# Scan loop of the SSM phase: state-times-C product and carry save moved from GpSimd to VectorE, scaled-input stage moved from ScalarE to GpSimd

A Trainium2 kernel in raw Bass, reviewed for correctness before it was run.

## The reference

~~~python
import numpy as np
import jax
import jax.numpy as jnp
def _softmax(x, axis=-1):
    return jax.nn.softmax(x, axis=axis)
def _gelu(x):
    return jax.nn.gelu(x, approximate=True)
def _silu(x):
    return jax.nn.silu(x)
def _sigmoid(x):
    return jax.nn.sigmoid(x)
def _layernorm(x, axis=-1, eps=1e-05):
    m = jnp.mean(x, axis=axis, keepdims=True)
    v = jnp.var(x, axis=axis, keepdims=True)
    return (x - m) / jnp.sqrt(v + eps)
def _scatter_add(tgt, idx, src, axis=0):
    return tgt.at[idx].add(src)
def _segment_sum(src, seg, n):
    return jax.ops.segment_sum(src, seg, n)
kernel_name = 'mk_cond_seq_d2_seqx_r4_8cc434'
def setup_inputs(seed: int=0):
    np.random.seed(seed)
    _w = jnp.asarray
    def _rec_inputs():
        import jax
        import jax.numpy as jnp
        _rk = jax.random.key(seed)
        x = -0.0002928 + 1 * jax.random.normal(jax.random.fold_in(_rk, 1), (2, 1024, 256), jnp.float32)
        _lenS = 1024 - jax.random.randint(jax.random.fold_in(_rk, 7), (2,), 0, max(1, 1024 // 4) + 1, jnp.int32)
        _lenS2 = 1024 - jax.random.randint(jax.random.fold_in(_rk, 8), (2,), 0, max(1, 1024 // 4) + 1, jnp.int32)
        cond_1024 = 0.000887014 + 1.03683 * jax.random.normal(jax.random.fold_in(_rk, 11), (2, 256), jnp.float32)
        _validS = jnp.arange(1024)[None, :] < _lenS[:, None]
        _validS2 = jnp.arange(1024)[None, :] < _lenS2[:, None]
        _causal = jnp.tril(jnp.ones((1024, 1024), dtype=bool))
        mask_BxS_ik0 = jnp.where(jnp.broadcast_to(_validS[:, :], (2, 1024)), 0, 1).astype(jnp.int32)
        return (x, cond_1024, mask_BxS_ik0)
    x, cond_1024, mask_BxS_ik0 = _rec_inputs()
    def _L0_cond_setup():
        import jax, jax.numpy as jnp
        import numpy as np
        B, L, D_MODEL, COND = (2, 512, 256, 256)
        D_STATE, EXPAND = (64, 2)
        D_INNER = EXPAND * D_MODEL
        MLP_H = 2 * D_MODEL
        EPS = 1e-05
        def _adaln(x, c, w, b):
            mod = (c @ w + b)[:, None, :]
            shift, scale, gate = jnp.split(mod, 3, axis=-1)
            mu = jnp.mean(x, axis=-1, keepdims=True)
            var = jnp.var(x, axis=-1, keepdims=True)
            normed = (x - mu) * jax.lax.rsqrt(var + EPS) * (1.0 + scale) + shift
            return (normed, gate)
        def _ssm(h, in_w, xproj_w, dt_bias, A_log, Dskip, out_w):
            xz = h @ in_w
            xs, z = jnp.split(xz, 2, axis=-1)
            xs = jax.nn.silu(xs)
            proj = xs @ xproj_w
            dt = jax.nn.softplus(proj[..., :D_INNER] + dt_bias)
            Bm = proj[..., D_INNER:D_INNER + D_STATE]
            Cm = proj[..., D_INNER + D_STATE:]
            A = -jnp.exp(A_log)
            def step(hst, ins):
                dt_t, B_t, C_t, x_t = ins
                dA = jnp.exp(dt_t[:, :, None] * A)
                hst = hst * dA + (dt_t * x_t)[:, :, None] * B_t[:, None, :]
                y_t = jnp.einsum('bds,bs->bd', hst, C_t)
                return (hst, y_t)
            tm = lambda a: jnp.swapaxes(a, 0, 1)
            h0 = jnp.zeros((h.shape[0], D_INNER, D_STATE), h.dtype)
            _, ys = jax.lax.scan(step, h0, (tm(dt), tm(Bm), tm(Cm), tm(xs)))
            y = jnp.swapaxes(ys, 0, 1) + xs * Dskip
            return y * jax.nn.silu(z) @ out_w
        key = jax.random.key(seed)
        ks = jax.random.split(key, 24)
        p = lambda i, shape, s=0.02: jax.random.normal(ks[i], shape, jnp.float32) * s
        inp = {'x': jax.random.normal(ks[0], (B, L, D_MODEL), jnp.float32), 'c': jax.random.normal(ks[1], (B, COND), jnp.float32), 'adaln_mamba_w': p(2, (COND, 3 * D_MODEL)), 'adaln_mamba_b': jnp.zeros((3 * D_MODEL,), jnp.float32), 'adaln_mlp_w': p(3, (COND, 3 * D_MODEL)), 'adaln_mlp_b': jnp.zeros((3 * D_MODEL,), jnp.float32), 'mlp_w1': p(4, (D_MODEL, MLP_H)), 'mlp_w2': p(5, (D_MODEL, MLP_H)), 'mlp_w3': p(6, (MLP_H, D_MODEL))}
        a_init = jnp.log(jnp.tile(jnp.arange(1, D_STATE + 1, dtype=jnp.float32), (D_INNER, 1)))
        for j, pre in enumerate(['fwd', 'bwd']):
            o = 7 + 6 * j
            inp[f'{pre}_in_w'] = p(o, (D_MODEL, 2 * D_INNER))
            inp[f'{pre}_xproj_w'] = p(o + 1, (D_INNER, D_INNER + 2 * D_STATE))
            inp[f'{pre}_dt_bias'] = jnp.zeros((D_INNER,), jnp.float32)
            inp[f'{pre}_A_log'] = a_init
            inp[f'{pre}_D'] = jnp.ones((D_INNER,), jnp.float32)
            inp[f'{pre}_out_w'] = p(o + 2, (D_INNER, D_MODEL))
        return inp
    _L0_cond_all = _L0_cond_setup()
    _L0_cond_in = {k: v for k, v in _L0_cond_all.items() if k in ('adaln_mamba_w', 'adaln_mamba_b', 'adaln_mlp_w', 'adaln_mlp_b', 'mlp_w1', 'mlp_w2', 'mlp_w3', 'fwd_in_w', 'fwd_xproj_w', 'fwd_dt_bias', 'fwd_A_log', 'fwd_D', 'fwd_out_w', 'bwd_in_w', 'bwd_xproj_w', 'bwd_dt_bias', 'bwd_A_log', 'bwd_D', 'bwd_out_w')}
    del _L0_cond_all
    def _L1_cond_setup():
        import jax, jax.numpy as jnp
        import numpy as np
        EMBED = 256
        HEADS = 16
        HEAD_DIM = EMBED // HEADS
        MLP = 4 * EMBED
        EPS = 1e-06
        def _adaln(x, c, norm_w, scale_w, scale_b, shift_w, shift_b):
            sc = jax.nn.silu(c)
            shift = sc @ shift_w.T + shift_b
            scale = jnp.clip(sc @ scale_w.T + scale_b + 1.0, 0.1, 10.0)
            norm = jnp.maximum(jnp.linalg.norm(x, axis=-1, keepdims=True) * x.shape[-1] ** (-0.5), EPS)
            h = x / norm * norm_w
            return h * scale[:, None, :] + shift[:, None, :]
        def _attention(x, attention_mask, qkv_w, proj_w, proj_b):
            B, N, C = x.shape
            qkv = (x @ qkv_w.T).reshape(B, N, 3, HEADS, HEAD_DIM)
            q = qkv[:, :, 0].transpose(0, 2, 1, 3)
            k = qkv[:, :, 1].transpose(0, 2, 1, 3)
            v = qkv[:, :, 2].transpose(0, 2, 1, 3)
            attn = jnp.einsum('bhnd,bhmd->bhnm', q, k) * HEAD_DIM ** (-0.5)
            mask = attention_mask[:, None, None, :]
            attn = jnp.where(mask == 0, -jnp.inf, attn)
            all_inf = jnp.all(attn == -jnp.inf, axis=-1, keepdims=True)
            attn = jnp.where(all_inf, 0.0, attn)
            p = jax.nn.softmax(attn, axis=-1)
            out = jnp.einsum('bhnm,bhmd->bhnd', p, v).transpose(0, 2, 1, 3).reshape(B, N, C)
            return out @ proj_w.T + proj_b
        def _mlp(x, w1, b1, w2, b2):
            h = x @ w1.T + b1
            x1, x2 = jnp.split(h, 2, axis=-1)
            return jax.nn.silu(x1) * x2 @ w2.T + b2
        key = jax.random.key(seed)
        ks = jax.random.split(key, 16)
        B, N, C = (2, 512, EMBED)
        x = jax.random.normal(ks[0], (B, N, C), dtype=jnp.float32)
        c = jax.random.normal(ks[1], (B, C), dtype=jnp.float32)
        attention_mask = jax.random.randint(ks[2], (B, N), 0, 2, dtype=jnp.int32)
        s = 0.02
        params = {'norm_w': jnp.ones((C,), jnp.float32), 'scale_w': s * jax.random.normal(ks[3], (C, C), jnp.float32), 'scale_b': s * jax.random.normal(ks[4], (C,), jnp.float32), 'shift_w': s * jax.random.normal(ks[5], (C, C), jnp.float32), 'shift_b': s * jax.random.normal(ks[6], (C,), jnp.float32), 'qkv_w': s * jax.random.normal(ks[7], (3 * C, C), jnp.float32), 'proj_w': s * jax.random.normal(ks[8], (C, C), jnp.float32), 'proj_b': s * jax.random.normal(ks[9], (C,), jnp.float32), 'mlp_w1': s * jax.random.normal(ks[10], (2 * MLP, C), jnp.float32), 'mlp_b1': s * jax.random.normal(ks[11], (2 * MLP,), jnp.float32), 'mlp_w2': s * jax.random.normal(ks[12], (C, MLP), jnp.float32), 'mlp_b2': s * jax.random.normal(ks[13], (C,), jnp.float32)}
        return {'x': x, 'c': c, 'attention_mask': attention_mask, **params}
    _L1_cond_all = _L1_cond_setup()
    _L1_cond_in = {k: v for k, v in _L1_cond_all.items() if k in ('norm_w', 'scale_w', 'scale_b', 'shift_w', 'shift_b', 'qkv_w', 'proj_w', 'proj_b', 'mlp_w1', 'mlp_b1', 'mlp_w2', 'mlp_b2')}
    del _L1_cond_all
    return {'x': x, 'cond_1024': cond_1024, 'mask_BxS_ik0': mask_BxS_ik0, 'L0_cond_adaln_mamba_w': _L0_cond_in['adaln_mamba_w'], 'L0_cond_adaln_mamba_b': _L0_cond_in['adaln_mamba_b'], 'L0_cond_adaln_mlp_w': _L0_cond_in['adaln_mlp_w'], 'L0_cond_adaln_mlp_b': _L0_cond_in['adaln_mlp_b'], 'L0_cond_mlp_w1': _L0_cond_in['mlp_w1'], 'L0_cond_mlp_w2': _L0_cond_in['mlp_w2'], 'L0_cond_mlp_w3': _L0_cond_in['mlp_w3'], 'L0_cond_fwd_in_w': _L0_cond_in['fwd_in_w'], 'L0_cond_fwd_xproj_w': _L0_cond_in['fwd_xproj_w'], 'L0_cond_fwd_dt_bias': _L0_cond_in['fwd_dt_bias'], 'L0_cond_fwd_A_log': _L0_cond_in['fwd_A_log'], 'L0_cond_fwd_D': _L0_cond_in['fwd_D'], 'L0_cond_fwd_out_w': _L0_cond_in['fwd_out_w'], 'L0_cond_bwd_in_w': _L0_cond_in['bwd_in_w'], 'L0_cond_bwd_xproj_w': _L0_cond_in['bwd_xproj_w'], 'L0_cond_bwd_dt_bias': _L0_cond_in['bwd_dt_bias'], 'L0_cond_bwd_A_log': _L0_cond_in['bwd_A_log'], 'L0_cond_bwd_D': _L0_cond_in['bwd_D'], 'L0_cond_bwd_out_w': _L0_cond_in['bwd_out_w'], 'L1_cond_norm_w': _L1_cond_in['norm_w'], 'L1_cond_scale_w': _L1_cond_in['scale_w'], 'L1_cond_scale_b': _L1_cond_in['scale_b'], 'L1_cond_shift_w': _L1_cond_in['shift_w'], 'L1_cond_shift_b': _L1_cond_in['shift_b'], 'L1_cond_qkv_w': _L1_cond_in['qkv_w'], 'L1_cond_proj_w': _L1_cond_in['proj_w'], 'L1_cond_proj_b': _L1_cond_in['proj_b'], 'L1_cond_mlp_w1': _L1_cond_in['mlp_w1'], 'L1_cond_mlp_b1': _L1_cond_in['mlp_b1'], 'L1_cond_mlp_w2': _L1_cond_in['mlp_w2'], 'L1_cond_mlp_b2': _L1_cond_in['mlp_b2']}
def reference(x, cond_1024, mask_BxS_ik0, L0_cond_adaln_mamba_w, L0_cond_adaln_mamba_b, L0_cond_adaln_mlp_w, L0_cond_adaln_mlp_b, L0_cond_mlp_w1, L0_cond_mlp_w2, L0_cond_mlp_w3, L0_cond_fwd_in_w, L0_cond_fwd_xproj_w, L0_cond_fwd_dt_bias, L0_cond_fwd_A_log, L0_cond_fwd_D, L0_cond_fwd_out_w, L0_cond_bwd_in_w, L0_cond_bwd_xproj_w, L0_cond_bwd_dt_bias, L0_cond_bwd_A_log, L0_cond_bwd_D, L0_cond_bwd_out_w, L1_cond_norm_w, L1_cond_scale_w, L1_cond_scale_b, L1_cond_shift_w, L1_cond_shift_b, L1_cond_qkv_w, L1_cond_proj_w, L1_cond_proj_b, L1_cond_mlp_w1, L1_cond_mlp_b1, L1_cond_mlp_w2, L1_cond_mlp_b2):
    import jax
    import jax.numpy as jnp
    def _L0_cond_ref(x, c, adaln_mamba_w, adaln_mamba_b, adaln_mlp_w, adaln_mlp_b, mlp_w1, mlp_w2, mlp_w3, fwd_in_w, fwd_xproj_w, fwd_dt_bias, fwd_A_log, fwd_D, fwd_out_w, bwd_in_w, bwd_xproj_w, bwd_dt_bias, bwd_A_log, bwd_D, bwd_out_w):
        import jax, jax.numpy as jnp
        import numpy as np
        B, L, D_MODEL, COND = (2, 512, 256, 256)
        D_STATE, EXPAND = (64, 2)
        D_INNER = EXPAND * D_MODEL
        MLP_H = 2 * D_MODEL
        EPS = 1e-05
        def _adaln(x, c, w, b):
            mod = (c @ w + b)[:, None, :]
            shift, scale, gate = jnp.split(mod, 3, axis=-1)
            mu = jnp.mean(x, axis=-1, keepdims=True)
            var = jnp.var(x, axis=-1, keepdims=True)
            normed = (x - mu) * jax.lax.rsqrt(var + EPS) * (1.0 + scale) + shift
            return (normed, gate)
        def _ssm(h, in_w, xproj_w, dt_bias, A_log, Dskip, out_w):
            xz = h @ in_w
            xs, z = jnp.split(xz, 2, axis=-1)
            xs = jax.nn.silu(xs)
            proj = xs @ xproj_w
            dt = jax.nn.softplus(proj[..., :D_INNER] + dt_bias)
            Bm = proj[..., D_INNER:D_INNER + D_STATE]
            Cm = proj[..., D_INNER + D_STATE:]
            A = -jnp.exp(A_log)
            def step(hst, ins):
                dt_t, B_t, C_t, x_t = ins
                dA = jnp.exp(dt_t[:, :, None] * A)
                hst = hst * dA + (dt_t * x_t)[:, :, None] * B_t[:, None, :]
                y_t = jnp.einsum('bds,bs->bd', hst, C_t)
                return (hst, y_t)
            tm = lambda a: jnp.swapaxes(a, 0, 1)
            h0 = jnp.zeros((h.shape[0], D_INNER, D_STATE), h.dtype)
            _, ys = jax.lax.scan(step, h0, (tm(dt), tm(Bm), tm(Cm), tm(xs)))
            y = jnp.swapaxes(ys, 0, 1) + xs * Dskip
            return y * jax.nn.silu(z) @ out_w
        h, gate = _adaln(x, c, adaln_mamba_w, adaln_mamba_b)
        h_fwd = _ssm(h, fwd_in_w, fwd_xproj_w, fwd_dt_bias, fwd_A_log, fwd_D, fwd_out_w)
        h_bwd = jnp.flip(_ssm(jnp.flip(h, 1), bwd_in_w, bwd_xproj_w, bwd_dt_bias, bwd_A_log, bwd_D, bwd_out_w), 1)
        x = x + gate * (h_fwd + h_bwd)
        h, gate = _adaln(x, c, adaln_mlp_w, adaln_mlp_b)
        mlp_out = jax.nn.silu(h @ mlp_w1) * (h @ mlp_w2) @ mlp_w3
        return x + gate * mlp_out
    def _L1_cond_ref(x, c, attention_mask, norm_w, scale_w, scale_b, shift_w, shift_b, qkv_w, proj_w, proj_b, mlp_w1, mlp_b1, mlp_w2, mlp_b2):
        import jax, jax.numpy as jnp
        import numpy as np
        EMBED = 256
        HEADS = 16
        HEAD_DIM = EMBED // HEADS
        MLP = 4 * EMBED
        EPS = 1e-06
        def _adaln(x, c, norm_w, scale_w, scale_b, shift_w, shift_b):
            sc = jax.nn.silu(c)
            shift = sc @ shift_w.T + shift_b
            scale = jnp.clip(sc @ scale_w.T + scale_b + 1.0, 0.1, 10.0)
            norm = jnp.maximum(jnp.linalg.norm(x, axis=-1, keepdims=True) * x.shape[-1] ** (-0.5), EPS)
            h = x / norm * norm_w
            return h * scale[:, None, :] + shift[:, None, :]
        def _attention(x, attention_mask, qkv_w, proj_w, proj_b):
            B, N, C = x.shape
            qkv = (x @ qkv_w.T).reshape(B, N, 3, HEADS, HEAD_DIM)
            q = qkv[:, :, 0].transpose(0, 2, 1, 3)
            k = qkv[:, :, 1].transpose(0, 2, 1, 3)
            v = qkv[:, :, 2].transpose(0, 2, 1, 3)
            attn = jnp.einsum('bhnd,bhmd->bhnm', q, k) * HEAD_DIM ** (-0.5)
            mask = attention_mask[:, None, None, :]
            attn = jnp.where(mask == 0, -jnp.inf, attn)
            all_inf = jnp.all(attn == -jnp.inf, axis=-1, keepdims=True)
            attn = jnp.where(all_inf, 0.0, attn)
            p = jax.nn.softmax(attn, axis=-1)
            out = jnp.einsum('bhnm,bhmd->bhnd', p, v).transpose(0, 2, 1, 3).reshape(B, N, C)
            return out @ proj_w.T + proj_b
        def _mlp(x, w1, b1, w2, b2):
            h = x @ w1.T + b1
            x1, x2 = jnp.split(h, 2, axis=-1)
            return jax.nn.silu(x1) * x2 @ w2.T + b2
        x = x + _attention(_adaln(x, c, norm_w, scale_w, scale_b, shift_w, shift_b), attention_mask, qkv_w, proj_w, proj_b)
        x = x + _mlp(_adaln(x, c, norm_w, scale_w, scale_b, shift_w, shift_b), mlp_w1, mlp_b1, mlp_w2, mlp_b2)
        return x
    x = _L0_cond_ref(x, cond_1024, L0_cond_adaln_mamba_w, L0_cond_adaln_mamba_b, L0_cond_adaln_mlp_w, L0_cond_adaln_mlp_b, L0_cond_mlp_w1, L0_cond_mlp_w2, L0_cond_mlp_w3, L0_cond_fwd_in_w, L0_cond_fwd_xproj_w, L0_cond_fwd_dt_bias, L0_cond_fwd_A_log, L0_cond_fwd_D, L0_cond_fwd_out_w, L0_cond_bwd_in_w, L0_cond_bwd_xproj_w, L0_cond_bwd_dt_bias, L0_cond_bwd_A_log, L0_cond_bwd_D, L0_cond_bwd_out_w)
    x = _L1_cond_ref(x, cond_1024, mask_BxS_ik0, L1_cond_norm_w, L1_cond_scale_w, L1_cond_scale_b, L1_cond_shift_w, L1_cond_shift_b, L1_cond_qkv_w, L1_cond_proj_w, L1_cond_proj_b, L1_cond_mlp_w1, L1_cond_mlp_b1, L1_cond_mlp_w2, L1_cond_mlp_b2)
    return x
_drawn_inputs = setup_inputs
def setup_inputs(seed=0):
    import zlib
    import numpy as np
    out = dict(_drawn_inputs(seed))
    spreads = {'L0_cond_adaln_mamba_b': (0.0, 0.1),
     'L0_cond_adaln_mlp_b': (0.0, 0.1),
     'L0_cond_fwd_dt_bias': (0.0, 0.1),
     'L0_cond_fwd_D': (1.0, 0.2),
     'L0_cond_bwd_dt_bias': (0.0, 0.1),
     'L0_cond_bwd_D': (1.0, 0.2),
     'L1_cond_norm_w': (1.0, 0.2)}
    factors = {}
    for name, (base, spread) in spreads.items():
        noise = np.random.default_rng([zlib.crc32(name.encode()), seed]).standard_normal(out[name].shape)
        drawn = base * np.exp(spread * noise) if base else spread * noise
        out[name] = jnp.asarray(drawn.astype(out[name].dtype))
    for name, factor in factors.items():
        out[name] = (out[name] * factor).astype(out[name].dtype)
    return out
~~~

## The kernel before

This version passed the check below.

Parts that the change does not touch are left out, as marked.

~~~python
import concourse.bass as bass
from concourse import mybir
from contextlib import ExitStack
P = 128
B, L, DM = 2, 1024, 256
DI, DS = 512, 64
HEADS, HD = 16, 16
HP = 32
MH0, MH1 = 512, 1024
C = DM // P
NI = DI // P
HALF = 512
HALVES = L // HALF
CHUNKS = B * HALVES
HG = HEADS // 4
QT = L // P
BIG = 1.0e30
PARTS = 3
Q_PARTS = (0, 0, 1, 0, 2, 1)
K_PARTS = (0, 1, 0, 2, 0, 1)
PLAIN = 6 * HD + 1
ROWS = PLAIN + PARTS
ONE_ROW = 6 * HD
LOADS = 16 * (12 + 1)
TWO_ONES = 1.0 + 2.0 ** -9 - 2.0 ** -16
BLOCK = 2 * QT
UNITS = 2 * B * HALVES
SCAN_TILES = UNITS * DS
STACKS = 3
SCORE_TILES = 4 * QT * HALVES
LEAD = 20
ROW_STEPS = (8, 10, 12, 14)
RECIP_STEPS = (6, 7, 9, 10)
SUMS_STEP = 4
U_TILES = SCAN_TILES * NI
U_BANKS = 3
RING = 3
PITCH = 3
SILU_STEP, SOFTPLUS_STEP, DTX_STEP = 29, 44, 46
SKIP_STEP = 50
BC_STORE_PAIR = 18
def build(nc, t):
    F32, I32, BF16 = mybir.dt.float32, mybir.dt.int32, mybir.dt.bfloat16
    ALU, ACT, AX = mybir.AluOpType, mybir.ActivationFunctionType, mybir.AxisListType
    ctx = ExitStack()
    with ctx:
        def sb(name, shape, dt=F32):
            return ctx.enter_context(nc.sbuf_tensor(name, shape, dt))
        def sem(name):
            return ctx.enter_context(nc.semaphore(name))
# ... lines 51 to 63 left out
        R_X, R_H, R_W = 0, 4096, 8192
        R_XS, R_DT, R_DTX, R_ZS = 13824, 17920, 22016, 26112
        R_DA, R_UH, R_C, R_UT, R_TMP = 30208, 34304, 40448, 42496, 46592
        R_BC = 42544
# ... lines 68 to 75 left out
        TB = HALF // P
# ... lines 77 to 87 left out
        R_PARTS, R_V, R_AW, R_MW = 16384, 22528, 30720, 34816
# ... lines 89 to 96 left out
        STACK_AT = (1, 0, 2)
# ... lines 98 to 103 left out
        NORM_AT = {"ln0": (24064, 28160), "ln1": (26112, 22016), "rms0": (26624, 28672), "rms1": (26624, 28672)}
# ... lines 105 to 139 left out
        psum = ctx.enter_context(nc.psum_tensor("psum", [P, 8, HALF], F32))
        qk_dram = nc.dram_tensor("qk_dram", [B, PARTS, 2, DM, L], BF16).ap()
        bc_dram = nc.dram_tensor("bc_dram", [UNITS, DS, HALF], F32).ap()
# ... lines 143 to 155 left out
        FREES = {"a": ("tile_free_act", 1), "d": ("tile_free_dve", 1), "x": ("x_updated", 1),
# ... lines 157 to 165 left out
        NORMS = ("ln0", "ln1", "rms0", "rms1")
        LATE_ORDER = [b * HALVES + half for d, b, _, half in map(unit, range(UNITS // 2, UNITS))]
        ORDER = {"ln0": list(range(CHUNKS)), "ln1": LATE_ORDER, "rms0": LATE_ORDER, "rms1": list(range(CHUNKS))}
        HIDDEN = {"ln1": MH0 // P, "rms1": MH1 // P}
# ... lines 170 to 176 left out
        START = steps("mean centre square sum std", "ln0", 0) + [("mods", 0)] + steps("scale", "ln0", 0)\
# ... lines 178 to 192 left out
        TURN = {u: {PITCH * k: step for k, step in enumerate(turns(u)) if step} for u in range(UNITS)}
# ... lines 194 to 231 left out
        QK_TILES = 2 * C * HALVES
        QK_ORDER = list(range(QK_TILES // 2, QK_TILES)) + list(range(QK_TILES // 2))
        LATE = [("out", UNITS - 1, c) for c in range(C)] + steps("mean centre square", "ln1", 3)\
# ... lines 235 to 251 left out
        END = [("proj", 0), ("proj", 1)] + steps("square sum std", "rms1", 0) + [("proj", 2)]\
# ... lines 253 to 261 left out
        def place_tiles(order, bank_of):
            for step in order:
# ... lines 264 to 276 left out
                if kind == "out":
                    d, b, hi, half = unit(at[0])
                    last_update[b * HALVES + half] = eaters.count("x")
                if kind == "down":
# ... lines 281 to 285 left out
        for u in range(UNITS):
            for st in range(DS):
                if pe_turn(u, st):
                    place_tiles([pe_turn(u, st)], lambda g: 4 + U_BANKS)
# ... lines 290 to 292 left out
        place_tiles(END, lambda g: 4 + g % 4)
        def eaten(g, who):
            return sum(e == who for e in eaters[:g + 1])
        def bank(g):
            return psum[:, banks[g], :]
        def free_bank(pe, was):
# ... lines 299 to 301 left out
            if kind == "u":
                pe.wait_ge(s["scan_done"], n + 1)
                return
            name, each = FREES[eaters[n]]
            pe.wait_ge(s[name], each * eaten(n, eaters[n]))
        def take(pe, g):
            free_bank(pe, before[g])
# ... lines 309 to 312 left out
        SIDE_BANKS = (5, 6, 7, 3)
        ALONE = SCORE_TILES + LEAD
        SIDE_FREES = {"scores": "scores_free", "rows_0": "rows_ready_0", "rows_1": "rows_ready_1",
# ... lines 316 to 320 left out
        BLOCKS = B * HG * HALVES
        ALL_SCORES = B * HG * SCORE_TILES
# ... lines 323 to 355 left out
        def tok(half):
            return slice(half * HALF, (half + 1) * HALF)
        def chunk(name, i):
            return divmod(ORDER[name][i], HALVES)
        block = ctx.enter_context(nc.Block())
        @block.sync
        def _(sp):
# ... lines 363 to 394 left out
            def store_c(u):
                sp.wait_ge(s["bc_rows_ready"], u + 1)
                sp.dma_start(bc_dram[u], bc_rows[DS:2 * DS, :]).then_inc(s["bc_out"], 16)
            store_c(0)
            for u in range(UNITS):
                sp.wait_ge(s["bc_out"], 16 * (u + 1))
                for pair in range(DS // 2):
                    p = u * DS // 2 + pair
                    if p >= 2:
                        sp.wait_ge(s["prod_done"], 4 * (p - 1))
                    src = bc_dram[u, pair * 2:pair * 2 + 2, :]
                    sp.dma_start(c_rows[:, p % 2], src.partition_broadcast(P)).then_inc(s[f"c_in_{p % 2}"], 16)
                    if pair == BC_STORE_PAIR and u < UNITS - 1:
                        store_c(u + 1)
# ... lines 409 to 437 left out
            for u in range(B * HG):
                b, hg = divmod(u, HG)
                if u == 1:
                    sp.wait_ge(s["x_updated"], eaten(first["down", "ln1", CHUNKS - 1, C - 1], "x"))
                    load(w_up1, kp(t["up1_w"], 0), "mlp1_in")
                    load(w_down1, kp(t["down1_w"], 0), "mlp1_in")
# ... lines 444 to 456 left out
                sp.dma_start(stack[u % STACKS][ONE_ROW:ONE_ROW + 1, 1],
                             mask_b[:, b:b + 1, :].to_broadcast([1, 4, L])).then_inc(s[f"stack_in_{u % STACKS}"], 16)
            for q in range(CHUNKS):
                b, half = chunk("rms1", q)
                sp.wait_ge(s["x_updated"], eaten(first["down", "rms1", q, C - 1], "x"))
                for c in range(C):
                    sp.dma_start(t["out"][b, c * P:(c + 1) * P, tok(half)], x[:, c, b, tok(half)])\
                      .then_inc(s["store_out"], 16)
            sp.wait_ge(s["store_out"], 16 * CHUNKS * C)
        @block.gpsimd
        def _(pool):
            pool.memset(ident[:, :], 0.0).then_inc(s["const_ready"], 1)
            pool.memset(sum_sel[:, :], 0.0).then_inc(s["const_ready"], 1)
            pool.memset(ones[:, :], 1.0).then_inc(s["const_ready"], 1)
            pool.memset(mean_w[:, :], 1.0 / DM).then_inc(s["const_ready"], 1)
            pool.memset(ident_b[:, :], 0.0).then_inc(s["const_ready"], 1)
            pool.memset(top_parts[:, :, :, :], 1.0).then_inc(s["const_ready"], 1)
            pool.memset(eps[:, :], 1e-5).then_inc(s["const_ready"], 1)
            pool.wait_ge(s["const_ready"], 7)
            pool.affine_select(out=ident[:, :], in_=ident[:, :], compare_op=ALU.not_equal, fill=1.0,
                               base=0, pattern=[[-1, P]], channel_multiplier=1).then_inc(s["const_ready"], 1)
            sel = sum_sel[:, :].rearrange("p (j e) -> p j e", e=HP)
            pool.affine_select(out=sel, in_=sel, compare_op=ALU.not_equal, fill=1.0, base=-HD,
                               pattern=[[-HP, 4], [0, HP]], channel_multiplier=1).then_inc(s["const_ready"], 1)
            pool.affine_select(out=ident_b[:, :], in_=ident_b[:, :], compare_op=ALU.not_equal, fill=1.0,
                               base=0, pattern=[[-1, P]], channel_multiplier=1).then_inc(s["const_ready"], 1)
            def make_dtx(u):
                pool.wait_ge(s["dt_ready"], u + 1)
                pool.tensor_tensor(tmp, dt_[:, u % 2], xs[:, u % 2], ALU.mult).then_inc(s["dtx_ready"], 1)
            make_dtx(0)
            for u in range(UNITS):
                d, b, hi, half = unit(u)
                for st in range(DS):
                    w = u * DS + st
                    p = w // 2
                    h_now = hs[:, w % RING]
                    if w % 2 == 0:
                        pool.wait_ge(s[f"c_in_{p % 2}"], 16 * (p // 2 + 1))
                    for k in range(2):
                        f = k * NI // 2
                        pool.wait_ge(s["scan_done"], NI * w + f + NI // 2)
                        if hi == 0:
                            pool.tensor_copy(carry[:, st, f:f + NI // 2], h_now[:, f:f + NI // 2, 0 if d else HALF - 1])\
                                .then_inc(s["carry_saved"], 1)
                            pool.wait_ge(s["carry_saved"], 2 * (DS * (d * B + b) + st) + k + 1)
                        c_row = c_rows[:, p % 2, w % 2].unsqueeze(1).to_broadcast([P, NI // 2, HALF])
                        pool.tensor_tensor(h_now[:, f:f + NI // 2], h_now[:, f:f + NI // 2], c_row, ALU.mult)\
                            .then_inc(s["prod_done"], 1)
                    if st == DTX_STEP and u < UNITS - 1:
                        make_dtx(u + 1)
            pool.wait_ge(s["reduce_done"], U_TILES)
            pool.memset(arena[:, R_AW + 1024:R_AW + 4096], 0.0).then_inc(s["pad_zero"], 1)
            pool.wait_ge(s["pad_zero"], 1)
            for at, name, count in ((STACK_AT[0], "x_updated", eaten(first["down", "ln1", 1, C - 1], "x")),
                                    (STACK_AT[1], "x_updated", eaten(first["down", "ln1", CHUNKS - 1, C - 1], "x")),
                                    (STACK_AT[2], "qk_out", 16 * 2 * PARTS * B)):
                pool.wait_ge(s[name], count)
                if at != STACK_AT[0]:
                    pool.wait_ge(s["ones_set"], STACK_AT.index(at))
                pool.memset(arena[ONE_ROW:ROWS, R_W + at * 4096:R_W + (at + 1) * 4096], TWO_ONES)\
                    .then_inc(s["ones_set"], 1)
            for v in range(BLOCKS):
                u, qh = divmod(v, HALVES)
                b, hg = divmod(u, HG)
                pool.wait_ge(s["recip_ready"], 4 * (v + 1))
                pool.tensor_tensor(attnT[b][:, hg, tok(qh)], attn_sb[:, 0], attn_sb[:, 1], ALU.mult)\
                    .then_inc(s["attn_ready"], 1)
        @block.scalar
        def _(act):
            def square(name, i):
                b, half = chunk(name, i)
                n = CHUNKS * NORMS.index(name) + i
                if name.startswith("ln"):
                    act.wait_ge(s["centred"], (n + 1) * C)
                else:
                    act.wait_ge(s["x_updated"], NEED[name, i])
                if i >= 2:
                    act.wait_ge(s["tile_full"], first["sum", name, i - 2] + 1)
                src = (h if name.startswith("ln") else x)[:, :, b, tok(half)]
                act.activation(sq[name][:, i % 2], src, ACT.Square).then_inc(s["squared"], 1)
            def std(name, i):
                g = first["sum", name, i]
                act.wait_ge(s["tile_full"], g + 1)
                act.activation(rstd[name][:, i], bank(g), ACT.Sqrt,
                               bias=(eps[:, 0:1] if name.startswith("ln") else 0.0))\
                   .then_inc(s["tile_free_act"], 1)
            act.wait_ge(s["cond_in"], 16)
            act.activation(cond_silu[:, :, :], cond[:, :, :], ACT.Silu).then_inc(s["cond_silu_ready"], 1)
            act.wait_ge(s["const_ready"], 10)
            def silu_path(out, g):
                act.wait_ge(s["tile_full"], g + 1)
                act.activation(out, bank(g), ACT.Silu).then_inc(s["tile_free_act"], 1)
            def raw_dt(u, f):
                g = first["dt", u, f]
# ... lines 551 to 555 left out
                act.activation(dt_[:, u % 2, f], bank(g), ACT.Identity, bias=dt_bias[:, unit(u)[0], f:f + 1])\
                   .then_inc(s["tile_free_act"], 1)
                if f == NI - 1:
                    abs_dt(u)
            def abs_dt(u):
                act.wait_ge(s["tile_free_act"], eaten(first["dt", u, NI - 1], "a"))
                act.activation(tmp, dt_[:, u % 2], ACT.Abs).then_inc(s["exp_step"], 1)
            def log_dt(u):
                act.wait_ge(s["exp_step"], 3 * u + 1)
                act.activation(tmp, tmp, ACT.Exp, scale=-1.0).then_inc(s["exp_step"], 1)
                act.wait_ge(s["exp_step"], 3 * u + 2)
                act.activation(tmp, tmp, ACT.Ln, bias=1.0).then_inc(s["exp_step"], 1)
            def raw_path(out, g):
                act.wait_ge(s["tile_full"], g + 1)
                act.activation(out, bank(g), ACT.Copy).then_inc(s["tile_free_act"], 1)
            def silu(u):
                act.wait_ge(s["tile_free_act"], eaten(first["zs", u, NI - 1], "a"))
                act.activation(xs[:, u % 2], xs[:, u % 2], ACT.Silu).then_inc(s["silu_ready"], 1)
                act.activation(zs[:, u % 2], zs[:, u % 2], ACT.Silu).then_inc(s["silu_ready"], 1)
            def copy_dtxT(u, c):
                g = first["dtxT", u, c]
                act.wait_ge(s["tile_full"], g + 1)
                act.activation(dtxT[:, u % 2, c], bank(g), ACT.Copy).then_inc(s["tile_free_act"], 1)
            def copy_bT(u):
                g = first["bT", u]
                act.wait_ge(s["tile_full"], g + 1)
                act.activation(bT[:, u % 2], bank(g).rearrange("p (c r) -> p c r", r=P)[:, :, 0:DS], ACT.Copy)\
                   .then_inc(s["tile_free_act"], 1)
            def skip(u):
                act.wait_ge(s["dtx_ready"], u + 1)
                for f in range(NI):
                    act.activation(xs[:, u % 2, f], xs[:, u % 2, f], ACT.Copy,
                                   scale=d_skip[:, unit(u)[0], f:f + 1]).then_inc(s["skip_ready"], 1)
            def do(order):
                for kind, *at in order:
# ... lines 591 to 601 left out
                    if kind == "softplus":
                        log_dt(*at)
                    if kind == "bT":
                        copy_bT(*at)
                    if kind == "dtxT":
                        copy_dtxT(*at)
                    if kind == "skip":
# ... lines 609 to 622 left out
                    if kind == "second part":
                        act.wait_ge(s["rest_ready"], at[0] + 1)
                        act.activation(qk_parts[:, 1], qk, ACT.Copy).then_inc(s["mid_ready"], 1)
            def silu_up(name, i, m):
                if m % 2:
# ... lines 628 to 633 left out
                act.activation(out, bank(g), ACT.Silu,
                               bias=(b_up1[:, m // 2:m // 2 + 1] if name == "rms1" else 0.0))\
                   .then_inc(s["tile_free_act"], 1)
            def softmax_scale():
                act.wait_ge(s["any_full"], 1)
                act.activation(q_scale[:, :], psum[:, 0, 0:B], ACT.Copy, scale=HD ** -0.5)\
                   .then_inc(s["q_scale_ready"], 1)
                act.wait_ge(s["q_scale_ready"], 1)
            def copy_qk(b, m):
                if b and m == QK_ORDER[0]:
                    act.wait_ge(s["lo_ready"], b)
                g = first["qk", b, m]
                w, r = divmod(m, C * HALVES)
                c, half = divmod(r, HALVES)
                act.wait_ge(s["tile_full"], g + 1)
                act.activation(qk[:, w, c, tok(half)], bank(g), ACT.Copy,
                               scale=(1.0 if w else q_scale[:, b:b + 1])).then_inc(s["tile_free_act"], 1)
            def first_part(b):
                act.wait_ge(s["tile_free_act"], eaten(first["qk", b, QK_ORDER[-1]], "a"))
                if b:
                    act.wait_ge(s["qk_out"], 16 * 2 * PARTS * b)
                act.activation(qk_parts[:, 0], qk, ACT.Copy).then_inc(s["hi_ready"], 1)
            def copy_v(b, kt):
                g = first["v", b, kt]
                act.wait_ge(s["tile_full"], g + 1)
                act.activation(v_aug[:, b, kt].rearrange("p g e -> p (g e)"), bank(g), ACT.Copy)\
                   .then_inc(s["tile_free_act"], 1)
            do(START)
            act.wait_ge(s["a_ready"], 1)
            for u in range(UNITS):
                d, b, hi, half = unit(u)
                for st in range(DS):
                    w = u * DS + st
                    if st == 0:
                        act.wait_ge(s["tile_free_act"], eaten(first["dtxT", u, TB - 1], "a"))
                    if w >= 2:
                        act.wait_ge(s["u_full"], NI * (w - 1))
                    for c in range(TB):
                        act.activation(uT[:, w % 2, c], dtxT[:, u % 2, c], ACT.Copy, scale=bT[:, u % 2, c, st:st + 1])\
                           .then_inc(s["uT_ready"], 1)
                    if st == 0:
                        act.wait_ge(s["dt_ready"], u + 1)
                    for f in range(NI):
                        if w >= 2:
                            act.wait_ge(s["scan_done"], NI * (w - 2) + f + 1)
                        act.activation(decay[:, w % 2, f], dt_[:, u % 2, f], ACT.Exp, scale=a_neg[:, d, f, st:st + 1])\
                           .then_inc(s["decay_ready"], 1)
                    do(act_turns(u, st))
            do(LATE)
            def copy_attn(v):
                act.wait_ge(s["pv_done"], (v + 1) * QT)
                if v:
                    act.wait_ge(s["attn_ready"], v)
                act.activation(attn_sb[:, 0], psum[:, 4], ACT.Copy).then_inc(s["attn_copied"], 1)
            def copy_sums(v):
                act.wait_ge(s["sums_full"], v + 1)
                act.activation(attn_sb[:, 1], side_bank("sums", v), ACT.Copy).then_inc(s["sums_copied"], 1)
            def copy_max_rows(half, u, j):
                act.wait_ge(s[f"rows_full_{half}"], u * 4 + j + 1)
                act.activation(stack[u % STACKS][ONE_ROW:ROWS, 0, j, tok(half)],
                               side_bank(f"rows_{half}", 4 * u + j)[ONE_ROW:ROWS], ACT.Copy)\
                   .then_inc(s[f"rows_ready_{half}"], 1)
            for j in range(4):
                copy_max_rows(0, 0, j)
            for v in range(BLOCKS):
                for m in range(BLOCK):
                    w = v * BLOCK + m
                    if w >= 4:
                        act.wait_ge(s["pv_done"], w // 2 - 1)
                    for jj in range(2):
                        n = 2 * w + jj
                        act.wait_ge(s["s2_full"], n + 1)
                        act.activation(probs[:, w % 4, jj], psum[:, n % 3, :], ACT.Exp)\
# ... lines 707 to 717 left out
        def _(dve):
# ... lines 719 to 721 left out
            def modulation(part):
                g = first["mods", part]
                dve.wait_ge(s["tile_full"], g + 1)
                if part < 2:
                    dve.wait_ge(s["modw_in" if part else "mamba_w_in"], 112 if part else 32)
                    dve.tensor_tensor(mods[:, part], bank(g)[:, 0:6 * B].rearrange("p (a b) -> p a b", b=B),
                                      mod_b[:, part, :].unsqueeze(2).to_broadcast([P, 6, B]), ALU.add)\
                       .then_inc(s["tile_free_dve"], 1)
                    dve.wait_ge(s["tile_free_dve"], part + 1)
# ... lines 731 to 734 left out
                dve.tensor_tensor(cmod[:, :, :, :], bank(g)[:, 0:2 * C * B].rearrange("p (k c b) -> p k c b", k=2, b=B),
                                  cond_b[:, :, :].unsqueeze(3).to_broadcast([P, 2, C, B]), ALU.add)\
                   .then_inc(s["tile_free_dve"], 1)
                dve.wait_ge(s["tile_free_dve"], 3)
                dve.tensor_scalar(cmod[:, 1], cmod[:, 1], 1.0, 0.1, ALU.add, ALU.max).then_inc(s["mods_step"], 1)
                dve.wait_ge(s["mods_step"], 1)
                dve.scalar_tensor_tensor(cmod[:, 1], cmod[:, 1], 10.0,
                                         norm_w[:, :].unsqueeze(2).to_broadcast([P, C, B]), ALU.min, ALU.mult)\
                   .then_inc(s["mods_ready"], 1)
                dve.wait_ge(s["mods_ready"], 3)
            def centre(name, i):
# ... lines 746 to 748 left out
                for c in range(C):
                    dve.tensor_tensor(h[:, c, b, tok(half)], x[:, c, b, tok(half)], bank(g), ALU.subtract)\
                       .then_inc(s["centred"], 1)
            def scale(name, i):
                k = NORMS.index(name)
                n = CHUNKS * k + i
                b, half = chunk(name, i)
                r = rstd[name][:, i]
                centred = name.startswith("ln")
                dve.wait_ge(s["tile_free_act"], eaten(first["sum", name, i], "a"))
                if not centred:
                    dve.wait_ge(s["x_updated"], NEED[name, i])
# ... lines 761 to 765 left out
                src = out if centred else x[:, :, b, tok(half)]
                dve.tensor_tensor(out, src, r.unsqueeze(1).to_broadcast([P, C, HALF]), ALU.mult)\
                   .then_inc(s["normed"], 1)
                dve.wait_ge(s["normed"], n + 1)
                for c in range(C):
                    if centred:
                        mul, add = mods[:, k, C + c, b:b + 1], mods[:, k, c, b:b + 1]
                    else:
                        mul, add = cmod[:, 1, c, b:b + 1], cmod[:, 0, c, b:b + 1]
                    dve.tensor_scalar(out[:, c], out[:, c], mul, add, ALU.mult, ALU.add).then_inc(s["h_ready"], 1)
            def copy_rows(u):
                g = first["bc", u]
# ... lines 778 to 785 left out
            def add_output(u, c):
                d, b, hi, half = unit(u)
                g = first["out", u, c]
                xc = x[:, c, b, tok(half)]
                dve.wait_ge(s["tile_full"], g + 1)
                if u * C + c >= UNITS * C // 2:
                    dve.wait_ge(s["x_updated"], UNITS * C // 2)
                dve.scalar_tensor_tensor(xc, bank(g), mods[:, 0, 2 * C + c, b:b + 1], xc, ALU.mult, ALU.add)\
                   .then_inc(s["x_updated"], 1)
            def gate(name, i, m):
# ... lines 796 to 799 left out
                dve.wait_ge(s["tile_full"], g + 1)
                dve.wait_ge(s["tile_free_act"], eaten(first["up", name, i, m - 1], "a"))
                at = MH1 // P + m // 2
                add = b_up1[:, at:at + 1] if name == "rms1" else 0.0
                dve.scalar_tensor_tensor(gm, bank(g), add, gm, ALU.add, ALU.mult).then_inc(s["tile_free_dve"], 1)
            def update(name, i, c):
                b, half = chunk(name, i)
# ... lines 807 to 809 left out
                if name == "ln1":
                    o = dve.scalar_tensor_tensor(xc, bank(g), mods[:, 1, 2 * C + c, b:b + 1], xc, ALU.mult, ALU.add)
                else:
                    o = dve.scalar_tensor_tensor(xc, bank(g), b_down1[:, c:c + 1], xc, ALU.add, ALU.add)
# ... lines 814 to 822 left out
            def do(order):
                for kind, *at in order:
                    if kind == "mods":
                        modulation(*at)
                    if kind == "centre":
                        centre(*at)
                    if kind == "scale":
                        scale(*at)
                    if kind == "bc":
                        copy_rows(*at)
# ... lines 833 to 838 left out
                    if kind == "up":
                        gate(*at)
                    if kind == "down":
                        update(*at)
                    if kind == "mask":
                        key_mask()
                    if kind == "rest":
                        rest(*at)
                    if kind == "third part":
                        third_part(*at)
                    if kind == "ones of v":
                        ones_of_v(*at)
                    if kind == "first pass":
                        for w in range(*at):
                            score_max(w)
                            if w == SCORE_TILES - 1:
                                finish_max(0)
                    if kind == "proj":
                        add_attention(*at)
            def negate_a():
                dve.wait_ge(s["a_exp"], 1)
                dve.tensor_scalar(a_neg[:, :, :, :], a_neg[:, :, :, :], -1.0, None, ALU.mult)\
                   .then_inc(s["a_ready"], 1)
            do(START)
            def gate_y(u, f):
                dve.wait_ge(s["reduce_done"], NI * ((u + 1) * DS - 1) + f + 1)
                dve.tensor_tensor(zs[:, u % 2, f], psum[:, f, :], zs[:, u % 2, f], ALU.mult)\
                   .then_inc(s["gated"], 1)
            for u in range(UNITS):
                d, b, hi, half = unit(u)
                for st in range(DS):
                    w = u * DS + st
                    if hi:
                        dve.wait_ge(s["carry_saved"], 2 * (DS * (d * B + b) + st + 1))
                    for f in range(NI):
                        n = NI * w + f
                        if w >= RING:
                            dve.wait_ge(s["reduce_done"], NI * (w - RING) + f + 1)
                        dve.wait_ge(s["decay_ready"], n + 1)
                        dve.wait_ge(s["u_full"], n + 1)
                        way = slice(None, None, -1) if d else slice(None)
                        dve.tensor_tensor_scan(hs[:, w % RING, f, way], decay[:, w % 2, f, way],
                                               psum[:, 4 + n % U_BANKS, way],
                                               carry[:, st, f:f + 1] if hi else 0.0, op0=ALU.mult, op1=ALU.add)\
                           .then_inc(s["scan_done"], 1)
                        if u and st == 1:
                            gate_y(u - 1, f)
                    do(dve_turns(u, st))
            for f in range(NI):
                gate_y(UNITS - 1, f)
            def key_mask():
                dve.wait_ge(s["mask_in"], 16)
                dve.tensor_scalar(mask_f[:, :, :], mask_i[:, :, :], 0.0, None, ALU.not_equal)\
                   .then_inc(s["mask_step"], 1)
                dve.wait_ge(s["mask_step"], 1)
                dve.tensor_reduce(any_row[:, :], mask_f[:, :, :], axis=AX.X, op=ALU.max).then_inc(s["mask_step"], 1)
                dve.tensor_scalar(mask_d[:, :, :], mask_f[:, :, :], -1.0, BIG, ALU.add, ALU.mult)\
                   .then_inc(s["mask_step"], 1)
                dve.wait_ge(s["mask_step"], 3)
                for b in range(B):
                    dve.tensor_scalar(mask_b[:, b, :], mask_d[:, b, :], any_row[:, b:b + 1], None, ALU.mult)\
                       .then_inc(s["mask_ready"], 1)
            def rest(b):
                dve.wait_ge(s["hi_ready"], b + 1)
                dve.tensor_tensor(qk, qk, qk_parts[:, 0], ALU.subtract).then_inc(s["rest_ready"], 1)
            def third_part(b):
                dve.wait_ge(s["mid_ready"], b + 1)
                dve.tensor_tensor(qk_parts[:, 2], qk, qk_parts[:, 1], ALU.subtract).then_inc(s["lo_ready"], 1)
            def ones_of_v(b):
                dve.wait_ge(s["tile_free_act"], eaten(first["v", b, QT - 1], "a"))
                dve.memset(v_aug[:, b].rearrange("p t g (j e) -> p t (g j) e", e=HP)[:, :, :, HD:HD + 1], 1.0)\
                   .then_inc(s["v_ready"], 1)
            def score_max(w):
                u, m = divmod(w, 4 * QT * HALVES)
                j, r = divmod(m, QT * HALVES)
                qt, kh = divmod(r, HALVES)
                dve.wait_ge(s["scores_full"], w + 1)
                if m == 0 and u:
                    dve.wait_ge(s["top_ready"], 4 * u)
                dve.tensor_reduce(row_max[:, qt, j, kh:kh + 1], side_bank("scores", w), axis=AX.X, op=ALU.max)\
                   .then_inc(s["scores_free"], 1)
            def finish_max(u):
# ... lines 921 to 925 left out
                dve.wait_ge(s["top_ready"], 4 * u + 1)
                dve.tensor_scalar(top_parts[:, :, :, 1], top[:, :, :], -1.0, None, ALU.mult)\
                   .then_inc(s["top_ready"], 1)
                dve.wait_ge(s["top_ready"], 4 * u + 2)
                dve.scalar_tensor_tensor(top_rest[:, :, :], top[:, :, :], -1.0, top_parts[:, :, :, 1],
                                         ALU.mult, ALU.subtract).then_inc(s["max_step"], 1)
                dve.wait_ge(s["max_step"], u + 1)
                dve.tensor_copy(top_parts[:, :, :, 2], top_rest[:, :, :]).then_inc(s["top_ready"], 1)
# ... lines 934 to 936 left out
            def reciprocals(v, k):
                dve.wait_ge(s["sums_copied"], v + 1)
                part = attn_sb[:, 1, k * HALF // 4:(k + 1) * HALF // 4]
                dve.reciprocal(part, part).then_inc(s["recip_ready"], 1)
            do(LATE)
# ... lines 942 to 953 left out
        def _(pe):
# ... lines 955 to 993 left out
            def in_path(name, u, f):
                d, b, hi, half = unit(u)
                g = first[name, u, f]
                pe.wait_ge(s["ssm_w_in"], 32 * (d + 1))
# ... lines 998 to 1000 left out
            def x_proj(u, f, g):
                if u:
                    pe.wait_ge(s["silu_ready"], 2 * u)
                else:
                    pe.wait_ge(s["tile_free_act"], eaten(first["xs", u, NI - 1], "a"))
                yield from product(take(pe, g), [(xproj_w[:, c, f * P:(f + 1) * P], xs[:, u % 2, c]) for c in range(NI)])
            def turn_bT(u):
                pe.wait_ge(s["bc_rows_ready"], u + 1)
                dst = take(pe, first["bT", u])
                for c in range(TB):
                    o = pe.transpose(dst[:, c * P:(c + 1) * P], bc_rows[:, c * P:(c + 1) * P], ident[:, :])
                o.then_inc(s["tile_full"], 1)
                yield
            def turn_dtx(u, c):
                pe.wait_ge(s["dtx_ready"], u + 1)
                dst = take(pe, first["dtxT", u, c])
                for f in range(NI):
                    o = pe.transpose(dst[:, f * P:(f + 1) * P], tmp[:, f, c * P:(c + 1) * P], ident[:, :])
                o.then_inc(s["tile_full"], 1)
                yield
            def out_proj(u, c):
                d, b, hi, half = unit(u)
                pe.wait_ge(s["out_w_in"], 16 * (d + 1))
                pe.wait_ge(s["gated"], NI * (u + 1))
# ... lines 1025 to 1042 left out
            def down_tile(name, i, c):
                n = HIDDEN[name]
                w, gbuf = (w_down0, g0[i]) if name == "ln1" else (w_down1, g1[i % 2])
                pe.wait_ge(s["tile_free_dve"], eaten(first["up", name, i, 2 * n - 1], "d"))
                yield from product(take(pe, first["down", name, i, c]),
                                   [(w[:, m, c * P:(c + 1) * P], gbuf[:, m]) for m in range(n)])
# ... lines 1049 to 1072 left out
            def tile(kind, *at):
# ... lines 1074 to 1083 left out
                if kind == "bc":
                    yield from x_proj(at[0], NI, first["bc", at[0]])
                if kind == "bT":
                    yield from turn_bT(*at)
                if kind == "dtxT":
                    yield from turn_dtx(*at)
                if kind == "out":
# ... lines 1091 to 1110 left out
            def turn_u(w, f):
                n = NI * w + f
                if f == 0:
                    pe.wait_ge(s["uT_ready"], TB * (w + 1))
                dst = take_u(pe, n)
                for c in range(TB):
                    o = pe.transpose(dst[:, c * P:(c + 1) * P], uT[:, w % 2, c, f * P:(f + 1) * P], ident[:, :])
                o.then_inc(s["u_full"], 1)
            def reduce_state(w, f):
                u, st = divmod(w, DS)
# ... lines 1121 to 1125 left out
                if f % 2 == 0:
                    pe.wait_ge(s["prod_done"], 2 * w + f // 2 + 1)
                pe.matmul(psum[:, f, :], ident[:, :], hs[:, w % RING, f], start=False, stop=st == DS - 1)\
                  .then_inc(s["reduce_done"], 1)
# ... lines 1130 to 1188 left out
            do(LATE)
            pe.wait_ge(s["tile_free_act"], eaten(first["v", B - 1, QT - 1], "a"))
            pe.wait_ge(s["v_ready"], B)
            pe.wait_ge(s["scores_free"], ALONE)
# ... lines 1193 to 1212 left out
def kernel(**inputs):
# ... lines 1214 to 1240 left out
    t = {k: nc.dram_tensor(f"in_{k}", a.shape, mybir.dt.from_np(a.dtype), kind="ExternalInput").ap()
         for k, a in arrays.items()}
    t["out"] = nc.dram_tensor("out_xT", (B, DM, L), mybir.dt.float32, kind="ExternalOutput").ap()
# ... lines 1244 to 1247 left out
~~~

## The change

The change redistributes the per-state work of the selective scan. GpSimd now scales the transposed dt·x tile by B to build `uT`, which leaves ScalarE with only the decay exponentials and its side turns. VectorE multiplies each scanned state by the C row itself, in one instruction over all four feature blocks, and saves the carry column for the second half. The `carry_saved` waits are rescaled to one increment per state, while `prod_done` keeps its old scale by rising two at a time.

~~~diff
--- before.py
+++ after.py
@@ -487,22 +487,15 @@
             for u in range(UNITS):
                 d, b, hi, half = unit(u)
                 for st in range(DS):
                     w = u * DS + st
-                    p = w // 2
-                    h_now = hs[:, w % RING]
-                    if w % 2 == 0:
-                        pool.wait_ge(s[f"c_in_{p % 2}"], 16 * (p // 2 + 1))
-                    for k in range(2):
-                        f = k * NI // 2
-                        pool.wait_ge(s["scan_done"], NI * w + f + NI // 2)
-                        if hi == 0:
-                            pool.tensor_copy(carry[:, st, f:f + NI // 2], h_now[:, f:f + NI // 2, 0 if d else HALF - 1])\
-                                .then_inc(s["carry_saved"], 1)
-                            pool.wait_ge(s["carry_saved"], 2 * (DS * (d * B + b) + st) + k + 1)
-                        c_row = c_rows[:, p % 2, w % 2].unsqueeze(1).to_broadcast([P, NI // 2, HALF])
-                        pool.tensor_tensor(h_now[:, f:f + NI // 2], h_now[:, f:f + NI // 2], c_row, ALU.mult)\
-                            .then_inc(s["prod_done"], 1)
+                    if st == 0:
+                        pool.wait_ge(s["tile_free_act"], eaten(first["dtxT", u, TB - 1], "a"))
+                    if w >= 2:
+                        pool.wait_ge(s["u_full"], NI * (w - 1))
+                    for c in range(TB):
+                        pool.tensor_scalar(uT[:, w % 2, c], dtxT[:, u % 2, c], bT[:, u % 2, c, st:st + 1], 1.0,
+                                           ALU.mult, ALU.mult).then_inc(s["uT_ready"], 1)
                     if st == DTX_STEP and u < UNITS - 1:
                         make_dtx(u + 1)
             pool.wait_ge(s["reduce_done"], U_TILES)
             pool.memset(arena[:, R_AW + 1024:R_AW + 4096], 0.0).then_inc(s["pad_zero"], 1)
@@ -663,15 +656,8 @@
             for u in range(UNITS):
                 d, b, hi, half = unit(u)
                 for st in range(DS):
                     w = u * DS + st
-                    if st == 0:
-                        act.wait_ge(s["tile_free_act"], eaten(first["dtxT", u, TB - 1], "a"))
-                    if w >= 2:
-                        act.wait_ge(s["u_full"], NI * (w - 1))
-                    for c in range(TB):
-                        act.activation(uT[:, w % 2, c], dtxT[:, u % 2, c], ACT.Copy, scale=bT[:, u % 2, c, st:st + 1])\
-                           .then_inc(s["uT_ready"], 1)
                     if st == 0:
                         act.wait_ge(s["dt_ready"], u + 1)
                     for f in range(NI):
                         if w >= 2:
@@ -868,9 +854,9 @@
                 d, b, hi, half = unit(u)
                 for st in range(DS):
                     w = u * DS + st
                     if hi:
-                        dve.wait_ge(s["carry_saved"], 2 * (DS * (d * B + b) + st + 1))
+                        dve.wait_ge(s["carry_saved"], DS * (d * B + b) + st + 1)
                     for f in range(NI):
                         n = NI * w + f
                         if w >= RING:
                             dve.wait_ge(s["reduce_done"], NI * (w - RING) + f + 1)
@@ -882,8 +868,18 @@
                                                carry[:, st, f:f + 1] if hi else 0.0, op0=ALU.mult, op1=ALU.add)\
                            .then_inc(s["scan_done"], 1)
                         if u and st == 1:
                             gate_y(u - 1, f)
+                    if hi == 0:
+                        dve.wait_ge(s["scan_done"], NI * (w + 1))
+                        dve.tensor_copy(carry[:, st, :], hs[:, w % RING, :, 0 if d else HALF - 1])\
+                            .then_inc(s["carry_saved"], 1)
+                    p = w // 2
+                    if w % 2 == 0:
+                        dve.wait_ge(s[f"c_in_{p % 2}"], 16 * (p // 2 + 1))
+                    dve.wait_ge(s["scan_done"], NI * (w + 1))
+                    c_row = c_rows[:, p % 2, w % 2].unsqueeze(1).to_broadcast([P, NI, HALF])
+                    dve.tensor_tensor(hs[:, w % RING], hs[:, w % RING], c_row, ALU.mult).then_inc(s["prod_done"], 2)
                     do(dve_turns(u, st))
             for f in range(NI):
                 gate_y(UNITS - 1, f)
             def key_mask():
~~~

## The check

The check is the build for the chip, then a run in the instruction-level simulator with its race detector on. The run must end, and the outputs must be finite and agree with the reference within bounds. The ways it can end:

A. it passes
B. a data race: two accesses to the same memory (SBUF, PSUM or DRAM) that nothing orders, a PSUM bank conflict among them
C. a semaphore race: a wait that different increments can meet, or an increment or clear that is not ordered with a wait and can change what the wait sees
D. deadlock or hang: instructions wait on each other for ever, whether the build finds the cycle, the simulator stops, or the run times out
E. NaN or inf turns up in an output or on the way
F. wrong values: finite, but they differ from the reference by more than the check allows
G. a read of memory that was never written or still holds another tile's data, or an access out of bounds
H. the build refuses the kernel: no space, an operand or instruction that the hardware rules do not allow, or a check of the builder such as low-precision accumulation
I. the chip stops the program with an error

## The review, before the run

**`uT`.** GpSimd now writes it and PE reads it.
- The reuse guard moved with the code: `pool.wait_ge(s["u_full"], NI * (w - 1))` means the transposes of w-2 are finished.
- `uT_ready` still rises TB = 4 per w, against PE's `TB * (w + 1)`.
- The inputs `dtxT` and `bT` come from ScalarE. They are covered at st 0 by `tile_free_act`, which was also the old ScalarE guard.
- ScalarE rewrites `dtxT[:, u%2]` only after a `tile_full` from PE. PE had by then waited on `uT_ready` for the old unit, so GpSimd's reads are ordered through PE. Safe.

**`prod_done`.** It rises 2 per w, so 2(w+1) after w.
- PE waits for 2w+1 at f=0 and 2w+2 at f=2. Both are met only after the whole product.
- The DMA of pair p waits for 4(p-1), which is exactly the end of pair p-2, so `c_rows[:, p % 2]` is free. Safe.
- An engine increment of 2 appears nowhere else in the visible code, which leaves a small build risk.

**`carry_saved`.** It rises 64 times per hi=0 unit.
- The hi=1 wait `DS * (d * B + b) + st + 1` matches, with d·B+b earlier hi=0 units.
- Overwriting `carry` for the next batch or direction follows `scan_done >= NI * (w + 1)`, so the old scan reads have retired. Safe.

**`hs` ring.** Scan w waits for `reduce_done` of w-3. The product waits for all four scans of w. PE reads after `prod_done`. Read-after-write is covered.

**Doubtful place: `hs` inside one hi=0 trip.** VectorE issues `dve.tensor_copy(carry[:, st, :], hs[:, w % RING, :, 0 if d else HALF - 1])`. It then issues `dve.tensor_tensor(hs[:, w % RING], hs[:, w % RING], c_row, ALU.mult)` in place over the same bytes.
- Between them stand a `c_in` wait on even w and a second `scan_done >= NI * (w + 1)`. That second value was already reached before the copy, so it orders nothing new. `c_in` comes from a DMA that waits for products of pair p-2, so it says nothing about this copy either.
- The removed GpSimd code had exactly the missing wait: after its copy came `pool.wait_ge(s["carry_saved"], ...)`, and only then the multiply.
- `score_max` guards a same-engine overwrite of `row_max` in the same way with `top_ready`. No unguarded same-engine overwrite after a read shows in the visible code.
- The first trip, w=0 with d=0 and hi=0, already has the pattern: column 511 of slot 0 is read, then written, with no completion wait.
- VectorE's queue is in order, so values would probably be right. The Trainium skill (VectorE: DVE Perf Modes) says the drain between instructions is no visibility fence, but its measurements concern read-after-write. Whether the detector demands a wait for write-after-read decides the result.

**Deadlock.**
- GpSimd stops in `make_dtx(u+1)` after producing `uT` for st 46. VectorE can still scan through st 46. With `SOFTPLUS_STEP` = 44, `dt_ready` should come at about 44.
- VectorE now waits for `c_in` before its turns. The DMA queue stops at pair 18 for `bc_rows_ready`, so the bc turn must come by st 37. It should be near st 30, just after `SILU_STEP` = 29. The turn tables are not shown, so a little risk stays.
- PE's reduce at f=0 now needs all four scans of w. A lag of at least three tiles is enough.

**Shapes and engines.** `carry[:, st, :]` and the `hs` column are both [P, NI]. `c_row` broadcasts to [P, NI, HALF]. GpSimd touches only SBUF here. Both VectorE tensor inputs start in the same quadrant.

**Numerics.** The same fp32 products are formed on other engines. No new uninitialised read appears.

The least trusted place is the carry copy followed by the in-place product without a `carry_saved` wait.

A 29%, B 56%, C 1%, D 6%, E 0.5%, F 1%, G 0.5%, H 5%, I 1%.

Forecast: B

## The result

The version failed with a data race.

~~~text
RaceCondition: Single-core race (core 0)
WRITE(arena) without proper synchronization with prior op READ(arena) which is DVE instruction #42, but this WRITE is only synchronized with DVE instructions through #41.
Prior Instruction I-9719 : DVE TensorCopy wait:S[scan_done]>=4 out=[dt.float32@carry_set:[[256, 128], [1, 4]]] in=[dt.float32@arena_set+34815:[[48640, 128], [512, 4]]]  update:S[carry_saved]++1
Current Instruction I-9722 : DVE TensorTensor out=[dt.float32@arena_set+34304:[[48640, 128], [1, 2048]]] in=[dt.float32@arena_set+34304:[[48640, 128], [1, 2048]], dt.float32@arena_set+40448:[[48640, 128], [0, 4], [1, 512]]] op=AluOpType.mult  update:S[prod_done]+=2
~~~

## The repair

A later version passed the same check. Against the failing version:

~~~diff
--- before.py
+++ after.py
@@ -867,18 +867,19 @@
                                                psum[:, 4 + n % U_BANKS, way],
                                                carry[:, st, f:f + 1] if hi else 0.0, op0=ALU.mult, op1=ALU.add)\
                            .then_inc(s["scan_done"], 1)
                         if u and st == 1:
                             gate_y(u - 1, f)
                     if hi == 0:
                         dve.wait_ge(s["scan_done"], NI * (w + 1))
                         dve.tensor_copy(carry[:, st, :], hs[:, w % RING, :, 0 if d else HALF - 1])\
                             .then_inc(s["carry_saved"], 1)
+                        dve.wait_ge(s["carry_saved"], DS * (d * B + b) + st + 1)
                     p = w // 2
                     if w % 2 == 0:
                         dve.wait_ge(s[f"c_in_{p % 2}"], 16 * (p // 2 + 1))
                     dve.wait_ge(s["scan_done"], NI * (w + 1))
                     c_row = c_rows[:, p % 2, w % 2].unsqueeze(1).to_broadcast([P, NI, HALF])
                     dve.tensor_tensor(hs[:, w % RING], hs[:, w % RING], c_row, ALU.mult).then_inc(s["prod_done"], 2)
                     do(dve_turns(u, st))
             for f in range(NI):
                 gate_y(UNITS - 1, f)
~~~

## Why

**The fault.** The two lines are in VectorE's scan loop, in units with `hi == 0`. First comes `dve.tensor_copy(carry[:, st, :], hs[:, w % RING, :, 0 if d else HALF - 1])`. Then comes `dve.tensor_tensor(hs[:, w % RING], hs[:, w % RING], c_row, ALU.mult)`. The copy reads one column of each of the four blocks of a ring slot, and the product overwrites the whole slot. No wait between them depends on the copy being finished.

**Which trip the message shows.**
- The copy carries `wait:S[scan_done]>=4`, and the code waits for `NI * (w + 1)` with NI = 4, so w = 0.
- `R_UH` is 34304, so slot 0 covers 34304 to 36351. The copy reads from 34815 = 34304 + 511 with step 512 and count 4. That is column `HALF - 1` of each block, so d = 0.
- The product writes 2048 elements from 34304, which includes all four of those columns. Its second input at 40448 is `R_C`, entry [0, 0] of `c_rows`.

**Why the waits in between do not help.** Two waits stand there when w is even.
- `c_in` comes from a DMA. For pair 0 the DMA waits for no product, and for pair p it waits for `prod_done` up to pair p-2. It cannot report this copy.
- The second `scan_done >= NI * (w + 1)` has the same value as the wait before the copy. It reports the fourth scan and nothing later. In this trip u = 0, so no `gate_y` runs, and the fourth scan is the VectorE operation just before the copy. This fits "only synchronized with DVE instructions through #41" when the copy is #42.

The copy signals only `carry_saved`. In the code shown of the failing version VectorE waits on that semaphore only in `hi` units, before the scans. The removed GpSimd code had the wait between copy and multiply: `pool.wait_ge(s["carry_saved"], 2 * (DS * (d * B + b) + st) + k + 1)`. It was lost in the move.

The same gap exists at every state of every `hi == 0` unit. That is four of the eight units, 256 trips by the code. The tool shown reports only the first, and the later ones are not run.

**The repair.** One line is added: `dve.wait_ge(s["carry_saved"], DS * (d * B + b) + st + 1)`. The copy is the only instruction shown that raises `carry_saved`, once per state. When this copy is issued, d·B+b earlier `hi == 0` units have given 64 each and this unit has given st. So the awaited value is reached only when this copy completes, and at w = 0 it is 1. The product then starts after the read has ended. That is a real order and not a silenced check.

The repair changes nothing else. The failing and passing versions therefore share the move of `uT` to GpSimd, the `prod_done` increment of 2, the rescaled `hi` wait and the repeated `scan_done` wait. None of these keeps the kernel from passing. In `hi == 0` units the repeated `scan_done` wait adds no order. In `hi` units it is the one that orders the product after the scans.

**Not settled.** No run without the new wait shows what values the failing version would have produced.

## On a chip

Harm on a chip is not shown. The Trainium skill (VectorE: DVE Perf Modes) measures stale data for an unguarded read after a write on VectorE, while here a read is followed by a write, which it does not measure. By the code, in the reported trip (d = 0) the copy reads four elements per partition and the first of them is the product's 512th output, so on an in-order engine the read very probably comes first; this is reasoning and not run. In units with d = 1 the copy reads column 0, which is the product's first output, so that margin is missing there.

## The review in hindsight

The review named the fault and the letter. The deciding step was the remark on the second `scan_done` wait: "That second value was already reached before the copy, so it orders nothing new." Together with the check that `c_in` comes from a DMA whose product wait reaches no further than pair p-2, it left no wait that could cover the copy. Comparison with the deleted GpSimd lines then showed which wait had been dropped, and the trip it singled out, w=0 with column 511 of slot 0, is the one in the message.

It left open whether the detector asks for a wait when one engine reads and then overwrites. The run settles that it does. The side worries about an increment of 2 and about deadlock are closed by the repaired version, which keeps all of those lines and passes.

## What to carry to other kernels

When work moves from one engine to another, list every wait of the old code, including waits of an engine on its own semaphore, and check that each has a counterpart. For an in-place update that follows a read of the same bytes, look for a wait that depends on the reader being finished, or an explicit drain. A wait whose value was already met before the reader was issued orders nothing about that reader. The race detector here demands this order even between two VectorE instructions.
